# A change to a kernel

A Trainium2 kernel in raw Bass. Each change is traced through the code before it is run; then its result is given, and at the end why.

## The inputs

The reference program's inputs, by name, type and shape:

~~~text
x: float32 [16, 56, 128]
ctx_1024: float32 [16, 1500, 128]
mask_BxSxS2_ik1: int32 [16, 56, 1500]
g_xattn: float32 [2]
g_ffn: float32 [2]
L0_xattn_Wq: float32 [128, 128]
L0_xattn_bq: float32 [128]
L0_xattn_Wk: float32 [128, 128]
L0_xattn_bk: float32 [128]
L0_xattn_Wv: float32 [128, 128]
L0_xattn_bv: float32 [128]
L0_xattn_Wo: float32 [128, 128]
L0_xattn_bo: float32 [128]
L0_ffn_gate_w: float32 [128, 8]
L0_ffn_w1: float32 [8, 128, 512]
L0_ffn_b1: float32 [8, 512]
L0_ffn_w2: float32 [8, 512, 128]
L0_ffn_b2: float32 [8, 128]
L1_xattn_wq_kernel: float32 [128, 128]
L1_xattn_wq_bias: float32 [128]
L1_xattn_wk_kernel: float32 [128, 128]
L1_xattn_wk_bias: float32 [128]
L1_xattn_wv_kernel: float32 [128, 128]
L1_xattn_wv_bias: float32 [128]
L1_xattn_wo_kernel: float32 [128, 128]
L1_xattn_wo_bias: float32 [128]
L1_ffn_gate_W: float32 [128, 8]
L1_ffn_W1: float32 [8, 128, 64]
L1_ffn_b1: float32 [8, 64]
L1_ffn_W2: float32 [8, 64, 128]
L1_ffn_b2: float32 [8, 128]
L1_ffn_Ws1: float32 [128, 64]
L1_ffn_bs1: float32 [64]
L1_ffn_Ws2: float32 [64, 128]
L1_ffn_bs2: float32 [128]
L1_ffn_route_scale: float32 []
~~~

## The kernel

This version passes the check below. Parts that the changes do not touch are left out, as marked.

~~~python
from contextlib import ExitStack
import concourse.bass as bass
from concourse import mybir
ALU = mybir.AluOpType
ACT = mybir.ActivationFunctionType
AX = mybir.AxisListType
F32 = mybir.dt.float32
F16 = mybir.dt.float16
I32 = mybir.dt.int32
LAYERS = 2
B, S, D, S2 = 16, 56, 128, 1500
H = 16
HD = D // H
PAIRS = H // 2
PR = 2 * HD
G = B // 2
T = 2 * S
NB = LAYERS * B
KT, KP = 12, 125
CH, CW = 3, 500
KPC = CW // KP
KW = 128
VW = PR + 2
# ... lines 24 to 32 left out
NMAX = CH * PAIRS
MAXES_PER_KT = NMAX // KT
E_LAG = 3
AV_LAG = E_LAG + 2
# ... lines 37 to 41 left out
E1, F1 = 8, 64
NE = 8
COLS = {}
_at = 0
for _name, _n in (("wk0", D), ("wq0", D), ("wq1", D), ("wv0", D), ("wk1", D), ("wv1", D),
                  ("bk0", 1), ("bk1", 1), ("gate0", NE), ("gate1", NE), ("b1_0", E0 * F0C),
                  ("b1_1", E1 * F1 // 128), ("ws1", F1)):
# ... lines 49 to 52 left out
def has_k(s):
    return -1 <= s <= NB - 2
def has_v(s):
    return 0 <= s <= NB - 1
def has_m(s):
    return 0 <= s <= NB - 1
def has_q(s):
    return s % 2 == 1 and -1 <= s <= NB - 3
def has_a(s):
    return s % 2 == 1 and 3 <= s <= NB + 1
def has_f(s):
    return s % 2 == 0 and 4 <= s <= NB + 2
def has_end(s):
    return s % 2 == 1 and 5 <= s <= NB + 3
def has_mask(s):
    return s == 4 or s % 2 == 0 and B <= s <= NB - 4
def sums_last(s):
    return s == NB + 1
def ends(s):
    return s == NB + 3
def is_batch(n):
    return 0 <= n < NB
# ... lines 75 to 78 left out
def kv_uses(s):
    uses = []
    if has_k(s):
        uses += [(2, "k0", 1), (4, "k1", 1), (6, "k2", 1)]
    if has_v(s):
        first = 7 if has_f(s) else 8
        uses += [(first, "v0", 1), (first + 1, "v1", 1), (10, "v2", 1)]
    return uses
def f_uses(s):
    ct = [(1, "ct", 1)] * has_m(s - 1)
    uses, layer0 = [], layer_of(s - 3) == 0
# ... lines 90 to 112 stand in the diff
    return [(1, u[1]) for u in uses(s - 1) if u[0] == KT - 1 and not is_mid(s - 1, u[1])]
def experts_of(l, i):
    if l == 0:
        return 2 * i, 2 * i + 1
    e = 4 * (i // 2) + i % 2
    return e, e + 2
def raw_columns(e):
    return slice(F0C * 128 * (e % 7), F0C * 128 * (e % 7 + 1))
def gelu_parts(s):
    return 0 if not has_f(s) else 4 if layer_of(s - 3) == 0 else 2
def columns_of(e):
    return slice(D * (e % 4), D * (e % 4 + 1))
def before(uses, s, freed=False):
    return sum(u[2] if freed else 1 for t in range(-1, s) for u in uses(t))
def upto(uses, s, name, freed=False):
    n = before(uses, s, freed)
    for u in uses(s):
        n += u[2] if freed else 1
        if u[1] == name:
            return n
    raise KeyError((s, name))
def links(s):
# ... lines 135 to 143 left out
    if has_f(s):
        n += 6 + 3 * (layer_of(s - 3) == 1)
    if ends(s):
        n += 4
    return n
def pool_links(s):
# ... lines 150 to 156 left out
    if has_end(s) and not ends(s):
# ... lines 158 to 161 left out
def b_total(n, c):
    return sum(96 if layer_of(t) == 0 else 80 if opens_layer(t) and c == CH - 1 else 64 for t in range(n + 1))
def q_total(n):
    return sum(96 if layer_of(t) == 0 else 64 if opens_layer(t) else 48 for t in range(n + 1))
def qexp_total(n):
    return sum(32 if layer_of(t) == 0 else 16 for t in range(n % 2, n + 1, 2))
# ... lines 168 to 172 left out
STEPS = range(-1, NB + 4)
# ... lines 174 to 176 left out
def build(nc, x, ctxT, mask, wpack, bqrow, bcast, wo, bvc, w1_0, w2_0, b2_0, w1_1, w2_1, b2_1, ws2, bs1, out):
    with ExitStack() as ctx:
        def sb(name, shape, dt=F32):
            return ctx.enter_context(nc.sbuf_tensor(name, shape, dt))
        def ps(name, shape):
            return ctx.enter_context(nc.psum_tensor(name, shape, F32))
        def sem(name):
            return ctx.enter_context(nc.semaphore(name))
# ... lines 185 to 190 left out
        gains = sb("gains", [128, 4])
        tbo = sb("tbo", [T, LAYERS, D])
# ... lines 193 to 197 left out
        w1b = sb("w1b", [128, E1, F1])
        w2b = sb("w2b", [128, E1 // 2, D])
        ws2b = sb("ws2b", [F1, D])
        bs1b = sb("bs1b", [F1, 1])
        b2x = sb("b2x", [NE + 1, LAYERS, D])
# ... lines 203 to 232 left out
        stf, mvf = sb("stf", [T, 6]), sb("mvf", [T, 2])
        veq, rsq, rkq = sb("veq", [T, 1]), sb("rsq", [T, 1]), sb("rkq", [T, 1])
        vef, rsf = sb("vef", [T, 1]), sb("rsf", [T, 1])
        xnq = sb("xnq", [T, D])
        xnqT = sb("xnqT", [128, T])
        keepT = sb("keepT", [1, T])
        qhi = sb("qhi", [128, 2, 2, S], F16)
        qlo = sb("qlo", [128, 2, 2, S], F16)
        head_of = sb("head_of", [128, LAYERS, 2])
        mx = sb("mx", [T, 2, CH, PAIRS])
        m8 = sb("m8", [T, PAIRS])
        cc = sb("cc", [T, 2, 2, HP], F16)
        ct = sb("ct", [2 * PAIRS, T], F16)
# ... lines 246 to 252 stand in the diff
        lg = sb("lg", [T, NE])
        lmax, lneg = sb("lmax", [T, 1]), sb("lneg", [T, 1])
        ge = sb("ge", [T, NE])
        g1, g2 = sb("g1", [T, NE]), sb("g2", [T, NE])
        gp = sb("gp", [T, NE])
        top, rest = sb("top", [T, 8]), sb("rest", [T, NE])
        gsp = sb("gsp", [T, NE])
        gden, grd = sb("gden", [T, 1]), sb("grd", [T, 1])
        gate = sb("gate", [T, NE + 1])
        gateT = sb("gateT", [NE + 1, T])
        HR = sb("HR", [128, E0 * F0C, T])
        w1raw = HR[:, :, :].rearrange("p c t -> p (c t)")
        ysc = sb("ysc", [T, 2, 4, D])
        acc = sb("acc", [T, 2, D])
        pMX = ps("pMX", [128, 3, 512])
# ... lines 268 to 270 left out
        pF = ps("pF", [128, 512])
# ... lines 272 to 291 left out
        qexp_in = [sem("qexp_in0"), sem("qexp_in1")]
        shift_in = sem("shift_in")
        mask_done, masksum_done, keep_done = sem("mask_done"), sem("masksum_done"), sem("keep_done")
        maskop_done = sem("maskop_done")
        khi_done, klo_done = sem("khi_done"), sem("klo_done")
        kv_ready, kv_free = sem("kv_ready"), sem("kv_free")
        mx_ready, max_done = sem("mx_ready"), sem("max_done")
        cc_ready = sem("cc_ready")
# ... lines 300 to 305 stand in the diff
        logit_done, gexp_done, gate_done = sem("logit_done"), sem("gexp_done"), sem("gate_done")
        ysum_done = sem("ysum_done")
        gelu_done = sem("gelu_done")
        w1_hi, w1_split = sem("w1_hi"), sem("w1_split")
        x_done = sem("x_done")
        dve_link, pool_link = sem("dve_link"), sem("pool_link")
        stored = sem("stored")
        passed = sem("passed")
# ... lines 314 to 316 left out
        def groups(f):
            return lambda s: sum(f(t) for t in range(-1, s))
        q_count, a_count, f_count, end_count = groups(has_q), groups(has_a), groups(has_f), groups(has_end)
        gelu_count = groups(gelu_parts)
# ... lines 321 to 337 left out
        def _(sp):
# ... lines 339 to 391 left out
            def step(st):
                s = st.s
                if has_m(s - 1):
                    sp.wait_ge(f_free, st.at(lambda s: upto(f_uses, s, "ct", True)))
                    apart(sp)
                    for h in range(2):
# ... lines 398 to 402 left out
                        sp.dma_start(to.rearrange("r p j q -> r (p j q)"), ct[PAIRS * h:PAIRS * (h + 1), :]
# ... lines 404 to 421 left out
                if s <= NB - 3:
# ... lines 423 to 428 left out
                if has_k(s):
                    key_chunk(st, 1, 0)
                    if has_q(s) and s >= 0:
                        sp.wait_ge(f_free, st.at(lambda s: upto(f_uses, s, "q", True)))
                        apart(sp)
                    if s >= 1:
                        sp.wait_ge(mx_ready, st.at(lambda s: NMAX * s))
# ... lines 436 to 455 left out
        def _(pool):
# ... lines 457 to 476 left out
            def links_before(s):
                return sum(pool_links(t) for t in range(-1, s))
            def low_part(st, c):
# ... lines 480 to 482 left out
                pool.wait_ge(kv_free, st.at(lambda s: upto(kv_uses, s, f"k{c}", True)))
# ... lines 484 to 503 left out
            def step(st):
                s = st.s
                linked = [0]
                def link(ins):
                    linked[0] += 1
                    ins.then_inc(pool_link, 1)
                    pool.wait_ge(pool_link, links_before(s) + linked[0])
                if has_q(s):
                    pool.wait_ge(statq_done, q_count(s) + 1)
                    apart(pool)
                    link(nc.gpsimd.tensor_scalar(veq[:, :], mvq[:, 1:2], EPS, None, ALU.add))
                    link(nc.gpsimd.tensor_tensor(rsq[:, :], veq[:, :], mhalf[:, :], ALU.pow))
# ... lines 516 to 518 left out
                    link(nc.gpsimd.tensor_tensor(rkq[:, :], rsq[:, :], keep[:, :], ALU.mult))
                    if s >= 1:
                        pool.wait_ge(f_ready, upto(f_uses, s - 2, "qT"))
                        apart(pool)
                    nc.gpsimd.tensor_scalar(xnq[:, :], xg((s + 1) // 2), mvq[:, 0:1], rkq[:, :],
                                            ALU.subtract, ALU.mult).then_inc(xnq_done, 1)
# ... lines 525 to 530 left out
                if is_batch(s - 2):
                    l = layer_of(s - 2)
                    pool.wait_ge(f_free, upto(f_uses, s, "sum", True))
                    apart(pool)
                    if s >= 4:
                        pool.wait_ge(f_ready, upto(f_uses, s - 2 + (s + 1) % 2, "y"))
                        apart(pool)
                    link(nc.gpsimd.tensor_tensor(OM[:, s % 2, :], OM[:, s % 2, :], rden[:, :], ALU.mult))
                    nc.gpsimd.tensor_tensor(ON[:, :, s % 2, :], OM[:, s % 2, :].rearrange("p (r q) -> p r q", r=2),
                                            bvE[:, l, :].unsqueeze(2).broadcast_to([128, 2, S]),
                                            ALU.add).then_inc(on_done, 1)
                mask_part(st, 2)
                low_part(st, 2)
                expert_low(st, 2)
                expert_low(st, 3)
                if has_a(s):
                    pool.wait_ge(statf_done, a_count(s) + 1)
                    apart(pool)
                    link(nc.gpsimd.tensor_scalar(vef[:, :], mvf[:, 1:2], EPS, None, ALU.add))
                    link(nc.gpsimd.tensor_tensor(rsf[:, :], vef[:, :], mhalf[:, :], ALU.pow))
# ... lines 551 to 564 stand in the diff
                    nc.gpsimd.tensor_tensor(acc[:, 1, :], ysc[:, 0, 0, :], ysc[:, 0, 1, :], ALU.add).then_inc(ysum_done, 1)
                    pool.wait_ge(ysum_done, end_count(s) + 1)
# ... lines 567 to 573 stand in the diff
                    pool.wait_ge(mask_in, 16 * (maskraw_count(s) + 1))
                    apart(pool)
                    nc.gpsimd.tensor_scalar(maskraw[:, :], maskin[:, :], 0, -BIG, ALU.is_equal, ALU.mult
                                            ).then_inc(mask_done, 1)
                assert linked[0] == pool_links(s), (s, linked[0], pool_links(s))
                if s <= NB - 3:
                    for c in range(CH):
                        cols = slice(c * CW, (c + 1) * CW)
                        if c == 0:
                            pool.wait_ge(c_in, st.at(lambda s: 16 * (s + 2)))
                            apart(pool)
                        if s >= 0:
                            pool.wait_ge(kv_ready, st.at(lambda s: upto(kv_uses, s, f"v{c}")))
# ... lines 587 to 593 left out
        def _(act):
# ... lines 595 to 610 left out
            def early_loads(s, kt):
                if s == -1 and kt == 5:
                    act.wait_ge(f_free, upto(f_uses, s, "q", True))
# ... lines 614 to 629 left out
                if s == 0 and kt == 8:
                    act.dma_start(b2x[0:NE, 0, :], b2_0).then_inc(f_in, 16)
                    act.dma_start(b2x[:, 1, :], b2_1).then_inc(f_in, 16)
                    act.dma_start(ws2b[:, :], ws2).then_inc(f_in, 16)
                    act.dma_start(bs1b[:, :], bs1).then_inc(f_in, 16)
                if s == 0 and kt == 11:
                    act.wait_ge(bc_in, 16)
                    nc.scalar.activation(gains[:, :], bc[:, GX:GX + 4], ACT.Tanh).then_inc(init_a, 1)
            def exps(st, kt, h):
                back, tile = tile_at(kt, E_LAG)
                if not is_batch(st.s - back):
                    return
                slot = tile % RING
                act.wait_ge(st_ready, st.at(lambda s: 2 * (KT * (s - back) + tile) + h + 1))
                if h == 0 and (st.s > back or tile >= RING):
                    act.wait_ge(av_done, st.at(lambda s: KT * (s - back) + tile - RING + 1))
                nc.scalar.activation(P[0:KP, slot, h * 4 * T:(h + 1) * 4 * T], pST[0:KP, h, 0:4 * T], ACT.Exp,
                                     scale=EXP_SCALE).then_inc(exp_done, 1)
            def gelus(s):
                act.wait_ge(f_free, upto(f_uses, s, "h7", True) if layer_of(s - 3) == 0 else upto(f_uses, s - 1, "h1", True))
                if layer_of(s - 3) == 0:
                    for part in range(4):
                        two = HR[:, 2 * F0C * part:2 * F0C * (part + 1), :]
                        nc.scalar.activation(two, two, ACT.Gelu).then_inc(gelu_done, 1)
                else:
                    nc.scalar.activation(HR[:, 0:4, :], HR[:, 0:4, :], ACT.Gelu).then_inc(gelu_done, 1)
                    nc.scalar.activation(HR[0:F1, 4, :], HR[0:F1, 4, :], ACT.Gelu).then_inc(gelu_done, 1)
            def step(st):
                s = st.s
                def evacuate(kt):
                    for use in [u[1] for u in kv_uses(s) if u[0] == kt]:
                        c = int(use[1])
                        act.wait_ge(kv_ready, st.at(lambda s: upto(kv_uses, s, use)))
# ... lines 663 to 675 left out
                for kt in range(KT):
                    side_by_side = has_m(s) and layer_of(s) == 0
                    if has_f(s) and kt == 10:
# ... lines 679 to 681 left out
                    if not side_by_side and not (has_f(s) and kt == 10):
                        evacuate(kt)
                    exps(st, kt, 1)
                    if side_by_side and not (has_f(s) and kt == 10):
# ... lines 686 to 694 left out
                    if kt == 11 and has_a(s):
                        act.wait_ge(logit_done, st.at(lambda s: a_count(s) + 1))
                        if layer_of(s - 2) == 0:
                            nc.scalar.activation(ge[:, :], lg[:, :], ACT.Exp, bias=lneg[:, :], scale=1.0
                                                 ).then_inc(gexp_done, 1)
                        else:
                            nc.scalar.activation(ge[:, :], lg[:, :], ACT.Exp, scale=-1.0).then_inc(gexp_done, 1)
                    if kt == 9 and has_f(s) and not sums_last(s + 1):
                        gelus(s)
                    if kt == 3 and sums_last(s):
# ... lines 705 to 707 left out
        def _(dve):
# ... lines 709 to 713 left out
            nc.vector.memset(b2x[:, 0, :], 0.0).then_inc(init_w, 1)
# ... lines 715 to 721 left out
            def scaled(name, width):
                a = COLS[name][0]
                return nc.vector.tensor_scalar(W[:, a:a + width], W[:, a:a + width], QK_SCALE, None, ALU.mult)
# ... lines 725 to 741 left out
            def key_bias():
                dve.wait_ge(bias_in, 16 * 5)
                nc.vector.tensor_scalar(bkp[:, :], bkp[:, :], QK_SCALE, None, ALU.mult).then_inc(init_b, 1)
# ... lines 745 to 752 left out
            def masks():
# ... lines 754 to 756 left out
                for k, (a, b) in enumerate(((0, HD), (HD, PR), (PR, PR + 1), (PR + 1, VW))):
                    nc.vector.tensor_reduce(rowmask[:, k:k + 1], ig[:, :, a:b], AX.XY, ALU.add).then_inc(init_l, 1)
                dve.wait_ge(init_l, 5)
                nc.vector.tensor_tensor(headmask[:, :], rowmask[:, 0:2], rowmask[:, 2:4], ALU.add).then_inc(init_l, 1)
            def output_biases():
# ... lines 762 to 764 left out
                for l in range(LAYERS):
                    nc.vector.tensor_scalar(tbo[:, l, :], bc[0:T, BO + l * D:BO + (l + 1) * D], gains[0:T, l:l + 1], None,
                                            ALU.mult).then_inc(init_l, 1)
                dve.wait_ge(init_l, 8)
            def links_before(s):
                return sum(links(t) for t in range(-1, s))
            def step(st):
                s = st.s
                linked = [0]
                def link(ins, alone=False):
                    linked[0] += 1
                    k = linked[0]
                    ins.then_inc(dve_link, 1)
                    dve.wait_ge(dve_link, st.at(lambda s: links_before(s) + k))
                    if alone:
                        apart(dve)
                def ready(sem_, uses, back, name):
                    dve.wait_ge(sem_, st.at(lambda s: upto(uses, s - back, name)))
                def freed(sem_, uses, back, name):
                    dve.wait_ge(sem_, st.at(lambda s: upto(uses, s - back, name, True)))
                def hidden(back, use):
                    e, t = int(use[1]), s - back
                    ready(f_ready, f_uses, back, use)
                    if layer_of(t - 2 if has_a(t) else t - 3) == 0:
                        nc.vector.tensor_tensor(
                            HR[:, F0C * e:F0C * (e + 1), :], pF[:, 0:F0C * T].rearrange("p (c t) -> p c t", c=F0C),
                            w("b1_0")[:, F0C * e:F0C * (e + 1)].unsqueeze(2).broadcast_to([128, F0C, T]),
                            ALU.add).then_inc(f_free, 1)
                    elif e == 0:
                        nc.vector.tensor_tensor(
                            HR[:, 0:4, :], pF[:, 0:4 * T].rearrange("p (c t) -> p c t", c=4),
                            w("b1_1").unsqueeze(2).broadcast_to([128, 4, T]), ALU.add).then_inc(f_free, 1)
                    else:
                        nc.vector.tensor_scalar(HR[0:F1, 4, :], pF[0:F1, 0:T], bs1b[:, 0:1], None, ALU.add
                                                ).then_inc(f_free, 1)
                def from_fh(back, use):
                    if use == "qT":
                        ready(f_ready, f_uses, back, use)
                        nc.vector.tensor_copy(xnqT[:, :], pF[:, 0:T]).then_inc(f_free, 1)
                        nc.vector.tensor_copy(keepT[:, :], pF[0:1, 128:128 + T]).then_inc(f_free, 1)
                    elif use == "q":
                        ready(f_ready, f_uses, back, use)
# ... lines 807 to 810 left out
                        q = pF[:, 0:T].rearrange("p (b q) -> p b q", b=2)
                        own = head_of[:, layer_of(s + 1), :]
                        for j in range(2):
                            link(nc.vector.tensor_scalar(qhi[:, :, j, :], q, own[:, j:j + 1], None, ALU.mult))
                        for j in range(2):
                            nc.vector.scalar_tensor_tensor(out=qlo[:, :, j, :], in0=q, scalar=own[:, j:j + 1],
                                                           in1=qhi[:, :, j, :], op0=ALU.mult, op1=ALU.subtract
                                                           ).then_inc(f_free, 1)
# ... lines 819 to 825 stand in the diff
                            dve.wait_ge(shift_in, 32 * (s - 1))
                        nc.vector.tensor_copy(ct[:, :], pF[0:2 * PAIRS, 0:T // 2].bitcast(F16)).then_inc(f_free, 1)
                    elif use == "sum":
                        if s > 2:
                            dve.wait_ge(on_done, st.at(lambda s: s - 2))
                        nc.vector.reciprocal(rden[:, :], pF[:, 0:T]).then_inc(f_free, 1)
                    elif use == "y":
                        if s >= 5:
                            dve.wait_ge(xnf_done, a_count(s))
                            dve.wait_ge(f_ready, upto(f_uses, s - 2, "xT"))
                        nc.vector.scalar_tensor_tensor(out=xnf[:, :], in0=pF[0:T, 0:D], scalar=gains[0:T, l:l + 1],
# ... lines 837 to 844 stand in the diff
                            link(nc.vector.tensor_copy(xnfT[:, :], pF[:, 0:T]))
                            link(nc.vector.tensor_copy(xfhi[:, :], pF[:, 0:T]))
                            nc.vector.tensor_tensor(xflo[:, :], pF[:, 0:T], xfhi[:, :], ALU.subtract).then_inc(f_free, 1)
                        else:
                            nc.vector.tensor_copy(xnfT[:, :], pF[:, 0:T]).then_inc(f_free, 1)
                    elif use == "lg":
                        nc.vector.tensor_copy(lg[:, :], pF[0:T, 0:NE]).then_inc(f_free, 1)
                        freed(f_free, f_uses, back, use)
                        if l == 0:
                            link(nc.vector.tensor_reduce(lmax[:, :], lg[:, :], AX.X, ALU.max))
                        nc.vector.tensor_scalar(lneg[:, :], lmax[:, :] if l == 0 else lg[:, 0:1], -1.0, None,
                                                ALU.mult).then_inc(logit_done, 1)
                    elif use == "gT":
                        nc.vector.tensor_copy(gateT[:, :], pF[0:NE + 1, 0:T]).then_inc(f_free, 1)
                    elif use == "yb":
# ... lines 860 to 874 stand in the diff
                    else:
                        from_fy(back, use)
                def shares(kt):
                    p = ge if layer_of(s - 3) == 0 else gp
                    if kt == 1:
                        dve.wait_ge(gexp_done, a_count(s))
                        if layer_of(s - 3) == 1:
                            link(nc.vector.tensor_scalar(g1[:, :], ge[:, :], 1.0, None, ALU.add))
                            link(nc.vector.reciprocal(g2[:, :], g1[:, :]))
                            link(nc.vector.tensor_scalar(gp[:, :], g2[:, :], bc[0:T, RS:RS + 1], None, ALU.mult))
                    if kt == 2:
                        link(nc.vector.max(out=top[:, :], in_=p[:, :]))
                    if kt == 3:
                        link(nc.vector.memset(top[:, 2:8], -1.0e30))
                        link(nc.vector.match_replace(out=rest[:, :], in_to_replace=top[:, :], in_values=p[:, :], imm_value=0.0))
                    if kt == 4:
                        link(nc.vector.tensor_tensor(gden[:, :], top[:, 0:1], top[:, 1:2], ALU.add))
                        link(nc.vector.tensor_tensor(gsp[:, :], p[:, :], rest[:, :], ALU.subtract))
                    if kt == 5:
                        link(nc.vector.reciprocal(grd[:, :], gden[:, :]))
                        nc.vector.tensor_scalar(gate[:, 0:NE], gsp[:, :], grd[:, :], None, ALU.mult).then_inc(gate_done, 1)
                def largest(m):
                    c, i = divmod(m, PAIRS)
                    p = HP * (1 - m % 2) + i // 2 if layer_of(s) == 0 else i
                    nc.vector.tensor_reduce(mx[:, s % 2, c, p:p + 1], pMX[0:T, m % 3, 0:CW], AX.X, ALU.max
                                            ).then_inc(max_done, 1)
                if s == 3:
                    dve.wait_ge(f_in, 16 * 4)
                for kt in range(KT):
# ... lines 904 to 907 left out
                    if kt == 0 and has_m(s - 1):
                        dve.wait_ge(max_done, st.at(lambda s: NMAX * s))
                        link(nc.vector.tensor_reduce(m8[:, :], mx[:, (s - 1) % 2, :, :].rearrange("t c p -> t p c"), AX.X, ALU.max))
                        if s > 1:
                            dve.wait_ge(f_ready, st.at(lambda s: upto(f_uses, s - 1, "ct")))
                        mh = m8[:, :].rearrange("t (h p) -> t h p", h=2)
                        link(nc.vector.tensor_scalar(cc[:, :, 0, :], mh, 1.0 / BIG, None, ALU.mult))
                        nc.vector.scalar_tensor_tensor(out=cc[:, :, 1, :], in0=cc[:, :, 0, :], scalar=-BIG, in1=mh,
                                                       op0=ALU.mult, op1=ALU.add).then_inc(cc_ready, 1)
                    if kt == AV_LAG and is_batch(s - 2):
                        dve.wait_ge(av_done, st.at(lambda s: KT * (s - 1)))
                        if s >= 4:
                            dve.wait_ge(on_done, st.at(lambda s: s - 3))
                        of = pO[:, 0:2 * T].rearrange("p (r j q) -> p j r q", r=2, j=2)
                        om = OM[:, s % 2, :].rearrange("p (r q) -> p r q", r=2)
                        link(nc.vector.tensor_scalar(om, of[:, 0], headmask[:, 0:1], None, ALU.mult))
                        nc.vector.scalar_tensor_tensor(out=om, in0=of[:, 1], scalar=headmask[:, 1:2], in1=om,
# ... lines 925 to 930 stand in the diff
                        largest(m)
                    for use in [u[1] for u in f_uses(s) if u[0] == kt and is_mid(s, u[1])]:
                        from_f(0, use)
                    if has_m(s):
                        m = MAXES_PER_KT * kt + 1
                        dve.wait_ge(mx_ready, st.at(lambda s: NMAX * s + m + 1))
                        largest(m)
                    if has_f(s):
                        shares(kt)
                    if ends(s) and kt == 3:
                        dve.wait_ge(x_done, end_count(s))
                        y0, y1 = ysc[:, 0, 0:2, :], ysc[:, 1, 0:2, :]
                        link(nc.vector.tensor_tensor(y0, y0, ysc[:, 0, 2:4, :], ALU.add))
                        link(nc.vector.tensor_tensor(y1, y1, ysc[:, 1, 2:4, :], ALU.add))
# ... lines 945 to 951 stand in the diff
                                                       op0=ALU.mult, op1=ALU.add).then_inc(x_done, 1)
                    if has_q(s) and kt == 1:
                        if s + 1 >= B:
                            dve.wait_ge(x_done, st.at(lambda s: (s + 1 - B) // 2 + 1))
                        if s >= 1:
                            dve.wait_ge(xnq_done, q_count(s))
                        if s == -1:
                            dve.wait_ge(x0_in, 16)
                        if s == 1:
                            dve.wait_ge(x_in, 16)
                        link(nc.vector.bn_stats(stq[:, :], xg((s + 1) // 2)), alone=True)
# ... lines 963 to 979 left out
        def _(pe):
# ... lines 981 to 989 left out
            def score_half(st, kt, h):
                back, tile = tile_at(kt, E_LAG)
                n = st.s - back
# ... lines 993 to 999 left out
                for i in range(HP):
# ... lines 1001 to 1004 left out
                    mm = nc.tensor.matmul(pST[0:keys.stop - keys.start, h, i * T:(i + 1) * T],
# ... lines 1006 to 1008 left out
                mm.then_inc(st_ready, 1)
            def weigh(st, kt):
                back, last = tile_at(kt, AV_LAG)
                if not is_batch(st.s - back) or last % 2 == 0:
                    return
                b = (st.s - back) % 2
                if last == 1:
                    pe.wait_ge(kv_free, st.at(lambda s: upto(kv_uses, s - back, "v2", True)))
                    if st.s > back:
                        pe.wait_ge(o_free, st.at(lambda s: s - back))
                for tile in (last - 1, last):
                    for r in range(2):
                        pe.wait_ge(exp_done, 2 * (KT * (st.s - back) + tile) + r + 1)
                        for g in range(4):
                            p = 4 * r + g
                            mm = nc.tensor.matmul(pO[32 * g:32 * g + VW, r * T:(r + 1) * T],
# ... lines 1025 to 1027 left out
                    mm.then_inc(av_done, 1)
            def max_scores(st, m):
# ... lines 1030 to 1035 left out
                if n > 0 or m > 2:
                    pe.wait_ge(max_done, NMAX * n + m - 2)
# ... lines 1038 to 1042 left out
                nc.tensor.matmul(pMX[0:T, m % 3, 0:CW], qmax[rows, b, slot, :, :].rearrange("r j q -> r (j q)"),
                                 kop[rows, b, slot, c * CW:(c + 1) * CW], start=True, stop=True).then_inc(mx_ready, 1)
            def step(st):
# ... lines 1046 to 1054 left out
                def free(sem_, uses, name):
                    first = before(uses, s) == 0 and uses(s)[0][1] == name
                    if not first:
                        def n(s):
                            u = [x for x in uses(s) if x[1] == name][0]
                            return upto(uses, s, name, True) - u[2]
                        pe.wait_ge(sem_, st.at(n))
                def project(kt):
                    for use in [u[1] for u in kv_uses(s) if u[0] == kt]:
                        c = int(use[1])
                        free(kv_free, kv_uses, use)
                        if use[0] == "k":
# ... lines 1067 to 1072 left out
                            for i, (m, x_) in enumerate(((Whi, Chi), (Whi, Clo), (Wlo, Chi))):
                                mm = nc.tensor.matmul(pKV[:, 0:CW], m[:, l, 0, :], x_[:, b, cols],
                                                      start=(i == 0), stop=(i == 2))
                        else:
                            l = layer_of(s)
                            for i in range(KPC):
                                first = (KPC * c + i) * KP
                                rows = min(KW, S2 - first)
                                cols = slice(first, first + rows)
                                for k, (x_, m) in enumerate(((Chi, Whi), (Chi, Wlo), (Clo, Whi))):
                                    mm = nc.tensor.matmul(pKV[0:rows, i * D:(i + 1) * D], x_[:, s % 2, cols], m[:, l, 1, :],
                                                          start=(k == 0), stop=(k == 2))
                        mm.then_inc(kv_ready, 1)
# ... lines 1086 to 1092 stand in the diff
                    elif use == "y":
                        pe.wait_ge(on_done, st.at(lambda s: s - 1))
                        l = layer_of(s - 2)
                        for r in range(2):
                            mm = nc.tensor.matmul(pF[0:T, 0:D], ON[:, r, :, :].rearrange("p b q -> p (b q)"), woE[:, l, r, :],
                                                  start=(r == 0), stop=(r == 1))
                    elif use == "xT":
                        pe.wait_ge(xnf_done, st.at(lambda s: a_count(s) + 1))
                        mm = nc.tensor.transpose(pF[:, 0:T], xnf[:, :], ident[0:T, 0:T])
                    elif use == "lg":
                        mm = nc.tensor.matmul(pF[0:T, 0:NE], xnfT[:, :], w(f"gate{layer_of(s - 2)}"),
                                              start=True, stop=True)
                    elif use == "gT":
                        pe.wait_ge(gate_done, st.at(lambda s: f_count(s) + 1))
                        mm = nc.tensor.transpose(pF[0:NE + 1, 0:T], gate[:, :], ident[0:T, 0:T])
                    elif use == "ct":
                        pe.wait_ge(cc_ready, st.at(lambda s: s))
                        mm = nc.tensor.transpose(pF[0:2 * PAIRS, 0:T // 2].bitcast(F16),
# ... lines 1111 to 1119 stand in the diff
                        if use == "y0" or use == "y1" and layer_of(s - 3) == 0:
                            pe.wait_ge(gelu_done, gelu_count(s) + (0 if sums_last(s) else 1 + int(use[1])))
                        if use == "y2":
                            pe.wait_ge(gelu_done, gelu_count(s))
# ... lines 1124 to 1132 stand in the diff
                                                          start=(c == 0), stop=(c == F0C - 1))
                            else:
# ... lines 1135 to 1141 stand in the diff
                        pe.wait_ge(xnq_done, st.at(lambda s: q_count(s) + 1))
                        nc.tensor.transpose(pF[:, 0:T], xnq[:, :], ident[0:T, 0:T])
                        nc.tensor.transpose(pF[0:1, 128:128 + T], keep[:, :], ident[0:T, 0:T]).then_inc(f_ready, 1)
                    elif use == "q":
                        l = layer_of(s + 1)
                        wq, bq = w(f"wq{l}"), bq_row[:, l * D:(l + 1) * D]
                        if l == 0:
                            wq = w("wk0")
                        if s == -1:
                            pe.wait_ge(init_q, 1)
                            pe.wait_ge(bias_in, 16 * 5)
                        nc.tensor.matmul(pF[:, 0:T], wq, xnqT[:, :], start=True, stop=False)
                        nc.tensor.matmul(pF[:, 0:T], bq, keepT[:, :],
                                         start=False, stop=True).then_inc(f_ready, 1)
                    else:
# ... lines 1157 to 1160 left out
                        if l == 0:
                            for c in range(F0C):
                                for i, (w1, x_) in enumerate(((w1hi, xfhi), (w1hi, xflo), (w1lo, xfhi))):
                                    mm = nc.tensor.matmul(pF[:, c * T:(c + 1) * T], w1[:, e, c * 128:(c + 1) * 128],
                                                          x_[:, :], start=(i == 0), stop=(i == 2))
                        elif e == 0:
                            for c in range(4):
                                mm = nc.tensor.matmul(
                                    pF[:, c * T:(c + 1) * T],
                                    w1b[:, 2 * c:2 * c + 2, :].rearrange("d e f -> d (e f)"),
                                    xnfT[:, :], start=True, stop=True)
                        else:
                            mm = nc.tensor.matmul(pF[0:F1, 0:T], w("ws1"), xnfT[:, :], start=True, stop=True)
                        mm.then_inc(f_ready, 1)
                def issue(use):
                    if use in ("qT", "q") or use[0] == "h":
                        product(use)
                    else:
                        small(use)
                def mids(kt):
                    for use in [u[1] for u in f_uses(s) if u[0] == kt and is_mid(s, u[1])]:
                        issue(use)
                for kt in range(KT):
# ... lines 1184 to 1187 left out
                    experts = [u[1] for u in f_uses(s) if u[0] == kt and early(u[1])]
                    if experts:
# ... lines 1190 to 1195 left out
                        small("y0")
                        small("y1")
# ... lines 1198 to 1207 left out
                    else:
                        if apart_ and not late:
                            max_scores(st, m0)
                        weigh(st, kt)
                        score_half(st, kt, 0)
                        if apart_ and late:
                            max_scores(st, m0)
                        mids(kt)
                        project(kt)
                        if apart_:
# ... lines 1218 to 1223 stand in the diff
    import numpy as np
    import concourse.bacc as bacc
    from concourse.bass_utils import run_bass_kernel_spmd
    def arr(name):
        return np.asarray(inputs[name])
    def pairs_last(a):
        return a.reshape(a.shape[:-1] + (PAIRS, PR)).swapaxes(-1, -2).reshape(a.shape)
    x0 = arr("x")
    wq = [arr("L0_xattn_Wq").T, arr("L1_xattn_wq_kernel")]
# ... lines 1233 to 1265 left out
~~~

## The check

Each version is built for the chip and then run in the instruction-level simulator with its race detector on. The run must end, and the outputs must be finite and agree with the reference within bounds. A version can fail by a data race, a semaphore race, a deadlock, NaN or inf, wrong values, a read of memory that it has not written, or a refusal by the build. The simulator fills memory that was never written with NaN and refuses most reads of bytes that still belong to an earlier tile.

## Change 1, to the kernel above

~~~diff
--- before.py
+++ after.py
@@ -90,23 +90,32 @@
     if has_q(s):
         uses += [(2, "qT", 2), (3, "q", 2)] if s < 0 else [(4, "qT", 2), (6, "q", 2)]
     if has_end(s) and not sums_last(s):
-        uses += [(1, "y2", 0), (2, "y3", 1), (3, "yb", 1)]
+        uses += [(1, "y2", 0), (2, "y3", 1), (3, "yb", 1)] * (not ends(s))
     if is_batch(s - 2):
         uses.append((6 - s % 2, "sum", 1))
-    if sums_last(s):
-        uses += [(5, "y0", 0), (5, "y1", 1), (6, "yb", 1)]
     if has_a(s):
-        uses += [(7, "y", 1)] + [(7, "y2", 0), (7, "y3", 1)] * sums_last(s)
-        uses += [(9, "xT", 1), (10, "h0", 1), (10, "lg", 1), (11, "h1", 1)]
+        uses += [(6 if sums_last(s) else 7, "y", 1), (9, "xT", 1)]
+        uses += [(10, "lg", 1), (10, "h0", 1)] if sums_last(s) else [(10, "h0", 1), (10, "lg", 1)]
+        uses += [(11, "h1", 1)]
     if has_f(s):
         if layer0:
             uses += [(k, f"h{e}", 1) for e, k in zip(range(2, 8), (0, 1, 2, 3, 7, 8))]
         uses.append((6, "gT", 1))
-    if has_f(s) and not sums_last(s + 1):
+    if has_f(s) and s < NB:
         uses += [(10, "y0", 0), (10, "y1", 1)]
     return sorted(ct + uses, key=lambda u: u[0])
+def last_uses(s):
+    if sums_last(s):
+        return [(5, "y0", 0), (5, "y1", 1), (7, "y2", 0), (7, "y3", 1), (7, "yb", 1)]
+    if s == NB + 2:
+        return [(10, "y0", 0), (10, "y1", 1)]
+    if ends(s):
+        return [(1, "yb", 1), (2, "y2", 0), (2, "y3", 1)]
+    return []
+def is_last(s, use):
+    return use in ("y0", "y1", "y2", "y3", "yb") and s > NB
 def is_mid(s, use):
-    return use in ("ct", "h0") or use == "sum" and s % 2 == 0
+    return use == "ct" or use == "h0" and not sums_last(s) or use == "sum" and s % 2 == 0
 def issued_before(uses, s, kt):
     if kt > 0:
         return [(0, u[1]) for u in uses(s) if u[0] == kt - 1 and not is_mid(s, u[1])]
@@ -246,7 +255,7 @@
         OM = sb("OM", [128, 2, T])
         rden = sb("rden", [128, T])
         ON = sb("ON", [128, 2, 2, S])
-        XF = sb("XF", [T, D])
+        XF = sb("XF", [T, 2, D])
         xnf = sb("xnf", [T, D])
         xnfT = sb("xnfT", [128, T])
         xfhi, xflo = sb("xfhi", [128, T], F16), sb("xflo", [128, T], F16)
@@ -300,6 +309,7 @@
         st_ready, exp_done = sem("st_ready"), sem("exp_done")
         av_done, o_free = sem("av_done"), sem("o_free")
         f_ready, f_free = sem("f_ready"), sem("f_free")
+        last_ready, last_free = sem("last_ready"), sem("last_free")
         statq_done, xnq_done = sem("statq_done"), sem("xnq_done")
         statf_done, xnf_done = sem("statf_done"), sem("xnf_done")
         on_done = sem("on_done")
@@ -551,14 +561,20 @@
                     if s >= 5:
                         pool.wait_ge(f_ready, upto(f_uses, s - 2, "xT"))
                         apart(pool)
-                    nc.gpsimd.tensor_scalar(xnf[:, :], XF[:, :], mvf[:, 0:1], rsf[:, :],
+                    nc.gpsimd.tensor_scalar(xnf[:, :], XF[:, s // 2 % 2, :], mvf[:, 0:1], rsf[:, :],
                                             ALU.subtract, ALU.mult).then_inc(xnf_done, 1)
                 if has_end(s) and not ends(s):
-                    pool.wait_ge(f_free, upto(f_uses, s if sums_last(s) else s - 1, "y1", True))
+                    if sums_last(s):
+                        pool.wait_ge(last_free, upto(last_uses, s, "y1", True))
+                    else:
+                        pool.wait_ge(f_free, upto(f_uses, s - 1, "y1", True))
                     apart(pool)
                     y0, y1 = ysc[:, 0, 0:2, :], ysc[:, 1, 0:2, :]
                     link(nc.gpsimd.tensor_tensor(y0, y0, ysc[:, 0, 2:4, :], ALU.add))
-                    pool.wait_ge(f_free, upto(f_uses, s, "y3", True))
+                    if sums_last(s):
+                        pool.wait_ge(last_free, upto(last_uses, s, "y3", True))
+                    else:
+                        pool.wait_ge(f_free, upto(f_uses, s, "y3", True))
                     apart(pool)
                     link(nc.gpsimd.tensor_tensor(y1, y1, ysc[:, 1, 2:4, :], ALU.add))
                     link(nc.gpsimd.tensor_tensor(y0, y0, y1, ALU.add))
@@ -567,7 +583,10 @@
                     apart(pool)
                     g = 2 + layer_of(s - 4)
                     link(nc.gpsimd.tensor_scalar(acc[:, 1, :], acc[:, 1, :], gains[0:T, g:g + 1], None, ALU.mult))
-                    pool.wait_ge(f_free, upto(f_uses, s, "yb", True))
+                    if sums_last(s):
+                        pool.wait_ge(last_free, upto(last_uses, s, "yb", True))
+                    else:
+                        pool.wait_ge(f_free, upto(f_uses, s, "yb", True))
                     apart(pool)
                     nc.gpsimd.tensor_tensor(xg((s - 5) // 2), acc[:, 1, :], acc[:, 0, :], ALU.add).then_inc(x_done, 1)
                 if has_mask(s):
@@ -819,7 +838,12 @@
                     else:
                         hidden(back, use)
                 def from_fy(back, use):
-                    ready(f_ready, f_uses, back, use)
+                    src, freeing = pF, f_free
+                    if is_last(s - back, use):
+                        ready(last_ready, last_uses, back, use)
+                        src, freeing = pMX[:, 2 if use == "yb" else int(use[1]) // 2, :], last_free
+                    else:
+                        ready(f_ready, f_uses, back, use)
                     l = layer_of(s - back - 2)
                     if use == "ct":
                         if s > 1:
@@ -837,8 +861,9 @@
                                                        in1=xg((s - back - 3) // 2), op0=ALU.mult, op1=ALU.add
                                                        ).then_inc(f_free, 1)
                         freed(f_free, f_uses, back, use)
-                        link(nc.vector.tensor_tensor(XF[:, :], xnf[:, :], tbo[:, l, :], ALU.add))
-                        link(nc.vector.bn_stats(stf[:, :], XF[:, :]), alone=True)
+                        xf = XF[:, (s - back) // 2 % 2, :]
+                        link(nc.vector.tensor_tensor(xf, xnf[:, :], tbo[:, l, :], ALU.add))
+                        link(nc.vector.bn_stats(stf[:, :], xf), alone=True)
                         nc.vector.bn_aggr(mvf[:, :], stf[:, :]).then_inc(statf_done, 1)
                     elif use == "xT":
                         if l == 0:
@@ -860,15 +885,15 @@
                         l = layer_of(s - 4)
                         if s >= 7:
                             dve.wait_ge(x_done, end_count(s))
-                        nc.vector.scalar_tensor_tensor(out=acc[:, 0, :], in0=pF[0:T, 0:D], scalar=gains[0:T, 2 + l:3 + l],
-                                                       in1=XF[:, :], op0=ALU.mult, op1=ALU.add).then_inc(f_free, 1)
+                        nc.vector.scalar_tensor_tensor(out=acc[:, 0, :], in0=src[0:T, 0:D], scalar=gains[0:T, 2 + l:3 + l],
+                                                       in1=XF[:, (s - back - 2) // 2 % 2, :], op0=ALU.mult, op1=ALU.add).then_inc(freeing, 1)
                     elif use in ("y1", "y3"):
                         k = int(use[1]) // 2
                         if k == 0 and end_count(s - back):
                             dve.wait_ge(ysum_done, end_count(s - back))
-                        nc.vector.tensor_tensor(ysc[:, k, :, :], pF[0:T, 0:4 * D].rearrange("t (e d) -> t e d", e=4),
+                        nc.vector.tensor_tensor(ysc[:, k, :, :], src[0:T, 0:4 * D].rearrange("t (e d) -> t e d", e=4),
                                                 gate[:, 4 * k:4 * k + 4].unsqueeze(2).broadcast_to([T, 4, D]),
-                                                ALU.mult).then_inc(f_free, 1)
+                                                ALU.mult).then_inc(freeing, 1)
                 def from_f(back, use):
                     if use in ("qT", "q") or use[0] == "h":
                         from_fh(back, use)
@@ -925,6 +950,8 @@
                                                        op0=ALU.mult, op1=ALU.add).then_inc(o_free, 1)
                     for back, use in issued_before(f_uses, s, kt):
                         from_f(back, use)
+                    for back, use in issued_before(last_uses, s, kt):
+                        from_f(back, use)
                     if has_m(s):
                         m = MAXES_PER_KT * kt
                         dve.wait_ge(mx_ready, st.at(lambda s: NMAX * s + m + 1))
@@ -945,7 +972,7 @@
                         link(nc.vector.tensor_tensor(y0, y0, y1, ALU.add))
                         link(nc.vector.tensor_tensor(acc[:, 1, :], ysc[:, 0, 0, :], ysc[:, 0, 1, :], ALU.add))
                     if ends(s) and kt == 11:
-                        dve.wait_ge(f_free, upto(f_uses, s, "yb", True))
+                        dve.wait_ge(last_free, upto(last_uses, s, "yb", True))
                         g = 2 + layer_of(s - 4)
                         nc.vector.scalar_tensor_tensor(out=xg((s - 5) // 2), in0=acc[:, 1, :],
                                                        scalar=gains[0:T, g:g + 1], in1=acc[:, 0, :],
@@ -1086,7 +1113,15 @@
                 def early(use):
                     return use in ("y0", "y1") and not sums_last(s)
                 def small(use):
-                    free(f_free, f_uses, use)
+                    into, signal = pF, f_ready
+                    if is_last(s, use):
+                        into, signal = pMX[:, 2 if use == "yb" else int(use[1]) // 2, :], last_ready
+                        if sums_last(s) and use == "y0":
+                            pe.wait_ge(max_done, NMAX * NB)
+                        if s == NB + 2 and use == "y0":
+                            pe.wait_ge(last_free, before(last_uses, s, True))
+                    else:
+                        free(f_free, f_uses, use)
                     if use == "sum":
                         pe.wait_ge(o_free, st.at(lambda s: s - 1))
                         mm = nc.tensor.matmul(pF[:, 0:T], sel[:, :], OM[:, s % 2, :], start=True, stop=True)
@@ -1111,9 +1146,12 @@
                                                  cc[:, :, :, :].rearrange("t h i p -> t (h i p)"), ident16[0:T, 0:T])
                     elif use == "yb":
                         l = layer_of(s - 4)
+                        if is_last(s, use):
+                            pe.wait_ge(gelu_done, gelu_count(s))
+                            pe.wait_ge(f_free, upto(f_uses, s - 1, "gT", True))
                         if l == 1:
-                            nc.tensor.matmul(pF[0:T, 0:D], HR[0:F1, 4, :], ws2b[:, :], start=True, stop=False)
-                        mm = nc.tensor.matmul(pF[0:T, 0:D], gateT[:, :], b2x[:, l, :], start=(l == 0), stop=True)
+                            nc.tensor.matmul(into[0:T, 0:D], HR[0:F1, 4, :], ws2b[:, :], start=True, stop=False)
+                        mm = nc.tensor.matmul(into[0:T, 0:D], gateT[:, :], b2x[:, l, :], start=(l == 0), stop=True)
                     else:
                         if s == 4 or s == 5:
                             pe.wait_ge(w2_in[int(use[1])], 32)
@@ -1124,9 +1162,9 @@
                         l = layer_of(s - 4 if s % 2 else s - 3)
                         i = int(use[1])
                         if l == 1 and i % 2:
-                            pe.wait_ge(f_ready, upto(f_uses, s, f"y{i - 1}"))
+                            pe.wait_ge(signal, upto(last_uses if is_last(s, use) else f_uses, s, f"y{i - 1}"))
                         for e in experts_of(l, i):
-                            o = pF[0:T, columns_of(e)]
+                            o = into[0:T, columns_of(e)]
                             if l == 0:
                                 for c in range(F0C):
                                     mm = nc.tensor.matmul(o, HR[:, F0C * e + c, :], w2a[:, e, c, :],
@@ -1135,7 +1173,7 @@
                                 half = slice(F1 * (e % 2), F1 * (e % 2 + 1))
                                 mm = nc.tensor.matmul(o, HR[half, e // 2, :], w2b[half, e // 2, :],
                                                       start=True, stop=True)
-                    mm.then_inc(f_ready, 1)
+                    mm.then_inc(signal, 1)
                 def product(use):
                     free(f_free, f_uses, use)
                     if use == "qT":
@@ -1218,6 +1256,8 @@
                             max_scores(st, m0 + 1)
                         score_half(st, kt, 1)
                     for use in [u[1] for u in f_uses(s) if u[0] == kt and not is_mid(s, u[1]) and not early(u[1])]:
+                        issue(use)
+                    for use in [u[1] for u in last_uses(s) if u[0] == kt]:
                         issue(use)
             run_steps(step)
 def kernel(**inputs):
~~~

### Trace

1. Hunks in order.
- Schedule: `f_uses` loses the y products of the tail; `last_uses` gives them for s=33, 34, 35; `is_last` and `is_mid` alter.
- `XF` becomes [T,2,D], 512 bytes more per partition.
- New semaphores `last_ready`, `last_free`.
- Pool: XF slot `s // 2 % 2`; y1, y3, yb waits at s=33 move to `last_free`.
- DVE: `from_fy` picks pF/f_free or a pMX bank/last_free; XF slots in "y" and "yb"; an extra `issued_before(last_uses, s, kt)` loop; the kt 11 wait at s=35.
- PE: `small` picks `into`/`signal`; new waits for max_done, last_free, gelu_done and gT; an extra issue loop.

2. Schedule by hand, NB=32. f_uses(32) = ct 1, sum 6, gT 6. f_uses(33) = sum 5, y 6, xT 9, lg 10, h0 10, h1 11. f_uses(34) = gT 6. f_uses(35) is empty. last_uses(33) = y0, y1 at 5 and y2, y3, yb at 7; (34) = y0, y1 at 10; (35) = yb 1, y2, y3 at 2. Ready totals after the three steps are 5, 7, 10; free totals are 3, 4, 6. Each product is issued once: the early `small("y0")` path depends on `experts` from f_uses, which is empty at 34.

3. Is h0 at s=33 issued and drained once? It is no longer mid, so PE issues lg then h0 at the end of kt 10, and DVE takes both at kt 11 in that order. `free` for h0 waits for lg's increment. That agrees with the count order.

4. PSUM banks. y0/y1 use pMX bank 0, y2/y3 bank 1, yb bank 2; each is [128,512] fp32, one bank. The max reads are closed by `pe.wait_ge(max_done, NMAX * NB)`. At s=34, y0 reuses bank 0 and waits for last_free 3, which covers all of s=33. At s=35, bank 2 and bank 1 were freed at counts 3 and 2, already observed by PE. Row tiles: y1 after y0 and y3 after y2 meet in one bank from rows 0-63 and 64-127; the wait on `signal` uses 1 and 3 at s=33, 6 at s=34, 10-1=9 at s=35, which match the order yb=8, y2=9, y3=10. The Trainium skill's PSUM page calls different row tiles in one bank a collision; these waits keep them apart.

5. Operands. yb needs gelu'd HR[0:F1,4] and gateT: `gelu_count(s)` and `upto(f_uses, s - 1, "gT", True)` cover both. y0 at 34 waits gelu_count(34)+1, the four-chunk Gelu; y2 at 35 comes after yb's full wait. The HR overwrite by h0 at s=33 waits for f_ready, raised by PE after y0-yb, and PE matmuls complete in program order.

6. XF slots. "y" at s=31 writes 15%2=1; yb at 33 reads 31//2%2=1. "y" at 33 writes 0; yb at 35 reads 33//2%2=0. At s=5, yb reads 3//2%2=1, written at s=3 (1). Pool reads its own step's slot. Could steps be rolled in a loop with a period of 2? Plain `xg((s + 1) // 2)` and counts without st.at show that every step is emitted separately.

7. Cycles at s=33. DVE kt 6: sum, then y0/y1; kt 7: y; kt 8: y2, y3, yb. PE kt 6 needs on_done, from Pool after sum. Pool then needs statf_done (DVE kt 7), makes xnf, and only then waits for last_free 1, 2, 3. DVE's y1 waits ysum_done 14, and yb waits x_done 14, both finished at s=31. Nothing closes a cycle. pool_links and links keep their call counts.

8. The waits removed with f_free need a look on DVE at s=34/35. At s=34 kt 11, "y1" writes `ysc[:, 0, :, :]` with then_inc(last_free), making 4. Who observes 4 before ysc[:,0] is read? At s=35 the `ends` block, kt 3, runs `link(nc.vector.tensor_tensor(y0, y0, ysc[:, 0, 2:4, :], ALU.add))` on the same DVE.
 In the earlier version PE's y2 at s=35 did `free(f_free, ...)`, which waited for y1's increment, and DVE waited for f_ready of y2; so DVE knew its own write was complete. Now `small` takes the is_last branch, whose last_free wait exists only for `s == NB + 2`, value 3. At s=35 PE's yb waits gelu_done and f_free of gT; y2 waits gelu_done; y3 waits last_ready. None waits for last_free 4.

9. Other covers for that pair: between them DVE issues yb (waits x_done 15 and last_ready 8) and y3 (last_ready 10). x_done 15 comes from Pool at s=33, which needs last_free 3. No link lies between: at s=35 has_m(34), has_f and has_q are false, and the s=34 shares links are at kt 1-5. The kt 11 wait for last_free 5 comes after the read. Lines 904-907 and 963-979 are left out; none printed adds a wait here. So a read and in-place write of ysc[:,0] follows a same-engine write with no semaphore.

10. Does engine order suffice? The Trainium skill's VectorE page says the DRAIN does not make a same-engine read-after-write safe without a semaphore; it measured one intervening op to hide the effect, and here there are two, so values would likely be right. The code itself links or waits for each DVE dependency: lg's `freed`, gden to grd, even acc[:,0] at kt 11. The y3 write to ysc[:,1] is covered by the y0 add's link, which completes after it in order. Only ysc[:,0] is bare.

11. Weighing: banks, counts, slots and cycles close; 512 bytes of SBUF is small. The one open access is y1's write at s=34 against the first final sum at s=35, the same on every schedule. A race detector that wants a semaphore on same-engine dependencies should report it; if it accepts queue order, the version would pass. The forecast is a data race.

Verdict before the run: it fails with a data race (chance of passing: 27 in 100).

### Result

The version failed with a data race.

~~~text
RaceCondition: Single-core race (core 0)
READ(ysc) without proper synchronization with prior op WRITE(ysc) which is DVE instruction #1577, but this READ is only synchronized with DVE instructions through #1576.
Prior Instruction I-9883 : DVE TensorTensor wait:S[ysum_done]>=15 out=[dt.float32@ysc_set:[[1024, 112], [1, 512]]] in=[dt.float32@pMX_set:[[1536, 112], [1, 512]], dt.float32@gate_set:[[9, 112], [1, 4], [0, 128]]] op=AluOpType.mult  update:S[last_free]++1
Current Instruction I-9891 : DVE TensorTensor wait:S[x_done]>=15 out=[dt.float32@ysc_set:[[1024, 112], [1, 256]]] in=[dt.float32@ysc_set:[[1024, 112], [1, 256]], dt.float32@ysc_set+256:[[1024, 112], [1, 256]]] op=AluOpType.add  update:S[dve_link]++1
~~~

## Trying a fix

Steps 8 to 10 found it: I-9883 is y1's write at s=34, I-9891 the first final sum at s=35, synchronized only through #1576. The final sums need a `last_free` wait; y3's count, 6, includes y1's 4 and y3's own write.

~~~diff
--- before.py
+++ after.py
@@ -966,4 +966,5 @@
                         shares(kt)
                     if ends(s) and kt == 3:
+                        dve.wait_ge(last_free, upto(last_uses, s, "y3", True))
                         dve.wait_ge(x_done, end_count(s))
                         y0, y1 = ysc[:, 0, 0:2, :], ysc[:, 1, 0:2, :]
~~~

Before the sum, DVE waits for `last_free` 6: three increments at s=33, one at s=34, then yb and y3 at s=35. All six come from DVE instructions issued earlier, so no cycle arises and no increment is left uncounted. No link count or memory size changes. Only the last sums and the store follow the failing read; a fault hidden there is a remaining risk, and a small one. Chance of passing: 91 in 100.

The patched version passed the check.

The check passed, so the reported pair is ordered and no later fault showed; the patched version was not run on a chip. The patch cures the fault. Count 4 would order that pair, and the first sum's link already covered y3's write, as step 10 says; count 6 also holds the first sum until yb and y3 finish, which that pair does not need. The kt 11 wait for 5 is now implied. The try's statement of what follows the failing read rests in part on left-out lines, the store's among them.

## Why change 1 failed

The rule that decides the case is that on VectorE a same-engine read after a write, with no explicit drain between them, needs a semaphore; it comes from the message and the Trainium skill's VectorE page. Before the change, y2's `free(f_free, f_uses, use)` on PE, followed by DVE's wait for `f_ready`, protected these lines.

On a chip harm is unlikely: that page found that one intervening DVE op removed the stale read, and yb and y3 stand between here. No chip run was made.

The trace in hindsight. The verdict before the run was right. Step 8 decided it and step 9 closed the other covers; the message's `ysum_done` 15 is the next count after the 14 that step 7 gave for s=33. Deciding counts that hold on recounting: ready totals 5, 7, 10 and free totals 3, 4, 6 in step 2; waits 1, 3, 6, 9 between row tiles in step 4. Step 6's claim that every step is emitted separately is inferred, since `run_steps` is left out; step 9 rested on unseen lines adding no wait, which the result bears out. Step 11's doubt, whether the detector accepts queue order, is settled: for this read after a write it does not. The trace named no second fault, and the patched version's pass fits its closing of banks, slots and cycles.

To carry over. When a drain's increment moves to a new semaphore and the matmul's free wait is skipped, check whether that wait was also what told the draining engine its own earlier write had completed. Follow each later same-engine read of that buffer back to a wait that shows the write complete, on the new semaphore or through another, such as a link on a later instruction of the same engine.
